# A change to a kernel

A Trainium2 kernel in raw Bass. Each change is traced through the code before it is run; then its result is given, and at the end why.

## The inputs

From the reference program:

~~~python
kernel_name = 'mk_conv_seq_d2_conv_nchw384_r4_2826e3'
~~~

The reference program's inputs, by name, type and shape:

~~~text
x: float32 [16, 96, 56, 56]
L0_conv_dw_w: float32 [96, 1, 7, 7]
L0_conv_dw_b: float32 [96]
L0_conv_ln_w: float32 [96]
L0_conv_ln_b: float32 [96]
L0_conv_w1: float32 [96, 384]
L0_conv_b1: float32 [384]
L0_conv_grn_gamma: float32 [384]
L0_conv_grn_beta: float32 [384]
L0_conv_w2: float32 [384, 96]
L0_conv_b2: float32 [96]
L1_conv_weight: float32 [96, 1, 3, 3]
L1_conv_bias: float32 [96]
~~~

## The kernel

This version passes the check below. Parts that the changes do not touch are left out, as marked.

~~~python
from contextlib import ExitStack
import numpy as np
import concourse.bass as bass
from concourse import mybir
ALU = mybir.AluOpType
ACT = mybir.ActivationFunctionType
AX = mybir.AxisListType
F32 = mybir.dt.float32
F32R = mybir.dt.float32r
BF16 = mybir.dt.bfloat16
I32 = mybir.dt.int32
U32 = mybir.dt.uint32
NIMG, C, H, W = 16, 96, 56, 56
HID = 4 * C
HW = H * W
PAIR = 2 * W
NPAIR = H // 2
JP = NPAIR + 1
CB = 4
RUN = 4 * W
NRUN = H // 4
CR = CB * NRUN
CM = 2 * CR
NI2 = NIMG // 2
IG = 4
G = NIMG // IG
NBATCH = C // CB
NBODY = NBATCH // 2
HALO = 2
SLOTS = NPAIR + 2 * HALO
NPIX = NIMG * NPAIR
NCOL = NIMG * JP
LSTEP = 64
TW = 2 * LSTEP
LPAD = LSTEP
CH = 448
NCH = HW // CH
MT = HID // 128
FIX = 65536.0
AHEAD = ((0, 1), (2,), (3,), ())
LN_EPS = 1e-6
GRN_EPS = 1e-6
SQ_SPLIT = 4
SQ_WIDE = SQ_SPLIT * CH
Z_USES = ((NCH + 1) // 2, NCH // 2)
LEAD = 2
def need(eng, sem, value):
    if isinstance(value, int) and value <= 0:
        return
    eng.wait_ge(sem, value)
def forwards(v, n):
    (part, (bank, _), (step, _)) = v.ap
    return bass.AP(tensor=v.tensor, offset=v.offset + W - 1,
                   ap=[part, [W, n], [bank, 2], [-1, W]])
def z_slot(p, t):
    return 2 * p + t % 2
def build(nc, x, dw_w, dw_b, ln_w, ln_b, w1, b1, grn_gamma, grn_beta, w2, b2, cw, cb, out):
    y_dram = nc.dram_tensor("y_scratch", (NIMG, C, H, W), F32)
    z_dram = nc.dram_tensor("z_scratch", (NIMG, C, H, W), F32)
    st_dram = nc.dram_tensor("stats_scratch", (NIMG, HW), F32)
    KA, KC = 4, 2
    lines_a = nc.dram_tensor("lines_a", (LPAD + C * TW * KA + TW + LPAD,), F32)
    lines_c = nc.dram_tensor("lines_c", (LPAD + C * TW * KC + TW + LPAD,), BF16)
    with ExitStack() as ctx:
        def sb(name, shape, dt=F32):
            return ctx.enter_context(nc.sbuf_tensor(name, shape, dt))
        def sem(name):
            return ctx.enter_context(nc.semaphore(name))
        ident = sb("ident", [128, 128])
        ones = sb("ones", [128, 128])
        halves = sb("halves", [128, MT])
        bias_a = sb("bias_a", [TW, C])
        bias_c = sb("bias_c", [TW, C])
        rk = sb("rk", [TW, C])
        ck = sb("ck", [TW, C])
# ... lines 76 to 93 left out
        gnx = sb("gnx", [128, MT])
        gsc = sb("gsc", [128, MT])
        ARENA, ARENA_R = 28672, 18816
# ... lines 97 to 111 left out
        conv, conv_r = Carve(arena, ARENA), Carve(arena_r, ARENA_R)
# ... lines 113 to 119 left out
        ost = conv(CM, 2, NI2, RUN)
        m2 = conv(TW, NPIX)
        dev = conv(TW, NPIX)
        dsq = conv(TW, 2, NPIX)
        rstd = conv(TW, NPIX)
        var = conv(TW, NPIX)
        root = conv(TW, NPIX)
        rstd_in = conv(TW, NPIX)
        res1 = conv(IG * NPAIR, G * PAIR)
        wa = conv(C, 49)
        wc = conv(C, 9)
        wc1 = conv(C, 9)
# ... lines 132 to 141 left out
        mlp, mlp_r = Carve(arena, ARENA), Carve(arena_r, ARENA_R)
        yraw = mlp_r(C, 2, HW).bitcast(F32)
        rb = mlp_r(C, 2, HW).bitcast(F32)
        yh = mlp_r(C, HW)
        yl = mlp_r(C, HW)
        hid0 = mlp(128, MT, HW)
        ct = mlp(C, 2, CH)
        xr = mlp(C, HW)
        rt = mlp(C, 2, CH).bitcast(I32)
        zt = mlp(C, 4, CH)
        sqd = mlp(128, SQ_WIDE // 2).bitcast(BF16)
        hid = [hid0, mlp(128, MT, HW)]
        BANK = 512
        psum = ctx.enter_context(nc.psum_tensor("psum", [128, 8, BANK], F32))
        bank = [psum[:, i, :] for i in range(8)]
        p_in, p_conv = bank[0:2], bank[2:4]
        p_back = {"a": [psum[:, 4:6, :]], "c": [psum[:, 4:6, :], psum[:, 6:8, :]]}
        mean = bank[6][:, 0:NPIX]
        p_stat = psum[:, 0:2, :]
        p_h, p_o = bank[0:3], bank[6:8]
        vt = [b[0:C, 0:CH] for b in bank[3:5]]
        dt = bank[5][0:C, 0:CH]
# ... lines 164 to 167 left out
        consts = sem("consts")
        prep = sem("prep")
# ... lines 170 to 176 left out
        stages = {k: {n: sem(f"{k}_{n}") for n in ("x0", "x1", "t0", "t1", "st0", "st1", "th", "tl", "tin", "xh", "xt",
                                                   "conv", "yt", "ytd", "back", "out")} for k in "ac"}
        wel = sem("wel")
        tables_turn = sem("tables_turn")
        m2_done = sem("m2_done")
        c_early = sem("c_early")
        var_ready = sem("var_ready")
        root_ready = sem("root_ready")
        stat_in = sem("stat_in")
        stat_t = sem("stat_t")
        stat_rows = sem("stat_rows")
        stat_out = sem("stat_out")
        y_in = [sem("y_in0"), sem("y_in1")]
        x_in = [sem(f"x_in{t}") for t in range(NCH)]
        r_in = [sem("r_in0"), sem("r_in1")]
        r_first = sem("r_first")
        t_in = [[sem(f"t_in{p}_{t}") for t in range(NCH)] for p in range(2)]
        scale_done = sem("scale_done")
        yh_ready = sem("yh_ready")
# ... lines 196 to 211 left out
        def tile_group(v, p, s, h):
            return v[:, p, :, HALO + h:HALO + NPAIR:2, IG * s:IG * s + IG]
        def bank_group(s, h):
            return p_in[s % 2][0:PAIR, IG * CR * h:IG * CR * (h + 1)].rearrange("p (i c m) -> p c m i", i=IG, c=CB)
# ... lines 216 to 218 left out
        def evicted(eng, S, b, s):
            if S is stages["a"]:
                need(eng, S["yt"], CB * b + s + 1)
            elif s == CB - 1:
                need(eng, S["ytd"], b + 1)
            else:
                need(eng, S["yt"], (CB - 1) * b + s + 1)
        def bodies(eng, body, peeled=1):
            for it in range(peeled):
                body(it, it == 0, False)
            with eng.Fori(peeled, NBODY - 1) as it:
                body(it, False, False)
            body(NBODY - 1, False, True)
        def steps(eng, step):
            step(0, 0)
            step(1, 1)
            step(2, 0)
            with eng.Fori(1, (NIMG - 2) // 2) as q:
                step(2 * q + 1, 1)
                step(2 * q + 2, 0)
            step(NIMG - 1, 1)
            step(NIMG, 0)
        x_v = x.rearrange("b c h w -> b c (h w)")
        y_v = y_dram.ap().rearrange("b c h w -> b c (h w)")
        z_v = z_dram.ap().rearrange("b c h w -> b c (h w)")
        out_v = out.rearrange("b c h w -> b c (h w)")
        NSMALL = 11
        block = ctx.enter_context(nc.Block())
        @block.sync
        def _(sp):
# ... lines 249 to 254 left out
            def store_lines(lines, made, zrow, kt):
                end = LPAD + C * TW * kt
                sp.dma_start(lines.ap()[LPAD:end].rearrange("(c n) -> c n", c=C), made).then_inc(lines_out, 16)
                sp.dma_start(lines.ap()[0:LPAD].rearrange("(o n) -> o n", o=1), zrow[:, 0:LPAD]).then_inc(lines_out, 16)
                sp.dma_start(lines.ap()[end:end + TW + LPAD].rearrange("(o n) -> o n", o=1), zrow).then_inc(lines_out, 16)
# ... lines 260 to 273 left out
            def conv_transfers(S, src, dst, tables):
                runs_of = dst.rearrange("(i g) c (m t) -> g (c m) i t", g=2, t=RUN)
                def store(b, s):
                    sp.wait_ge(S["out"], G * b + G)
                    for g in range(2):
                        sp.dma_start(runs_of[g][bass.ds(b * CR, CR)], ost[CR * g:CR * g + CR, s, :, :]).then_inc(S[f"st{s}"], 16)
                def body(it, first, last):
                    for s in range(2):
                        b = 2 * it + s
                        if not (last and s == 1):
                            need(sp, S["tin"], G * b)
                            load_rows(S, src, b + 1, 1 - s)
                            tables(b + 1, 1 - s)
                        if not (isinstance(b, int) and b < 2):
                            store(b - 2, s)
                bodies(sp, body, 2)
                for b in range(NBATCH - 2, NBATCH):
                    store(b, b % 2)
            for k in range(CB):
                for r in range(2):
                    shifted = bass.AP(tensor=lines_a, offset=k * (KA * TW) + LPAD + r * LSTEP - (W - 1), ap=[[1, W], [1, KA * TW]])
                    sp.dma_start(toep[W * r:W * r + W, 0, k, :], shifted).then_inc(t_first[k], 16)
            conv_transfers(stages["a"], x_v, y_v, tables_a)
            sp.wait_ge(lines_made, 2)
            store_lines(lines_c, lcb, zrow.bitcast(BF16)[:, 0:TW + LPAD], KC)
            for s in range(2):
                sp.wait_ge(stages["a"][f"st{s}"], 32 * NBODY)
            sp.wait_ge(lines_out, 6 * 16)
            def load_y(i, p):
                sp.dma_start(yraw[:, p, :], y_v[i]).then_inc(y_in[p], 16)
            def load_next(i, p, t):
                need(sp, scale_done, NCH * (i - 2) + t + 1)
                cols = slice(CH * t, CH * t + CH)
                sp.dma_start(yraw[:, p, cols], y_v[i][:, cols]).then_inc(t_in[p][t], 16)
                sp.dma_start(rb[:, p, cols], st_dram.ap().rearrange("(i o) t -> i o t", o=1)[i][:, cols].to_broadcast([C, CH])).then_inc(t_in[p][t], 16)
            def load_x(i, t):
                need(sp, v_ready, NCH * (i - 1) + t + 1)
                sp.dma_start(xr[:, CH * t:CH * t + CH], x_v[i][:, CH * t:CH * t + CH]).then_inc(x_in[t], 16)
            def store_z(i, p, t):
                sp.wait_ge(z_ready, NCH * i + t + 1)
                sp.dma_start(z_v[i][:, CH * t:CH * t + CH], zt[:, z_slot(p, t), :]).then_inc(z_out[z_slot(p, t)], 16)
            def step(i, p, more_y=True, more_x=True):
                for t in range(NCH):
                    if more_y:
                        load_next(i + 2, p, t)
                    store_z(i - 1, 1 - p, t)
                    if more_x:
                        load_x(i, t)
            load_y(0, 0)
            sp.wait_ge(r_in[0], 16)
            load_y(1, 1)
            for t in range(NCH):
                load_x(0, t)
            for t in range(NCH):
                load_next(2, 0, t)
            step(1, 1)
            step(2, 0)
# ... lines 331 to 336 left out
            def first_rows(i0, i1, done):
                rows_of = z_v.rearrange("(i g) c (m t) -> g (c m) i t", g=2, t=RUN)
                for g in range(2):
                    sp.dma_start(xin[CR * g:CR * g + CR, 0, i0:i1, :], rows_of[g][0:CR][:, i0:i1]).then_inc(done, 16)
# ... lines 341 to 346 left out
            for k in range(4):
                sp.wait_ge(z_out[k], 16 * Z_USES[k % 2] * NIMG // 2)
            first_rows(NI2 - 1, NI2, stages["c"]["x0"])
            conv_transfers(stages["c"], z_v, out_v, tables_c)
            for s in range(2):
                sp.wait_ge(stages["c"][f"st{s}"], 32 * NBODY)
        @block.gpsimd
        def _(pool):
            pool.memset(ident[:, :], 0.0).then_inc(prep, 1)
            pool.iota(rk[:, :].bitcast(I32), pattern=[[1, C]], base=1, channel_multiplier=0).then_inc(prep, 1)
            pool.memset(ones[:, :], 1.0).then_inc(consts, 1)
            pool.memset(halves[:, :], 0.5).then_inc(prep, 1)
            pool.wait_ge(prep, 3)
            pool.affine_select(out=ident[:, :], in_=ident[:, :], compare_op=ALU.not_equal, fill=1.0,
                               base=0, pattern=[[-1, 128]], channel_multiplier=1).then_inc(consts, 1)
            pool.wait_ge(consts, 2)
            A = stages["a"]
            pool.wait_ge(halo, 1)
            def table_low(b, s, p):
                pool.wait_ge(A["th"], CB * b + s + 1)
                need(pool, A["conv"], CB * (b - 2) + s + 1)
                pool.tensor_tensor(toep_l[:, p, s, :], toep[:, p, s, :], toep_h[:, p, s, :].bitcast(F32), ALU.subtract).then_inc(A["tl"], 1)
            for s in range(CB):
                table_low(0, s, 0)
            def add(it, first, last):
                for k in range(2 * CB):
# ... lines 373 to 375 left out
                    if not (last and p == 1):
                        for q in AHEAD[s]:
                            table_low(b + 1, q, 1 - p)
                    pool.wait_ge(wel, 3 * n + 3)
                    need(pool, m2_done, n)
                    pool.tensor_tensor(m2, m2, dsq[:, k % 2, :], ALU.add).then_inc(m2_done, 1)
            bodies(pool, add)
            pool.wait_ge(stages["a"]["conv"], C)
            def low(i, p, t):
                n = NCH * i + t
                pool.wait_ge(yh_ready, n + 1)
                need(pool, h_done, MT * (n + 1 - NCH))
                pool.tensor_tensor(yl[:, CH * t:CH * t + CH], ct[:, (t + p) % 2, :], yh[:, CH * t:CH * t + CH].bitcast(F32),
                                   ALU.subtract).then_inc(yn_ready, 1)
            def step(i, p):
                fixed = isinstance(i, int)
                for t in range(NCH):
                    if t == NCH - 1 and not (fixed and i == NIMG):
                        pool.wait_ge(ss_ready, i + 1)
                        pool.tensor_tensor(gx[:, :], ss3[:, :], halves[:, :], ALU.pow).then_inc(gx_ready, 1)
                    if not (fixed and i >= NIMG - 1):
                        low(i + 1, 1 - p, t)
# ... lines 398 to 404 left out
            S = stages["c"]
# ... lines 406 to 415 left out
        def _(pe):
# ... lines 417 to 426 left out
            def conv_stage(S, kt, slot0, parts, between=None):
# ... lines 428 to 464 left out
                def back_waits(b, s):
                    if s == 0:
                        if S is stages["c"]:
                            evicted(pe, S, b, CB - 2)
                        evicted(pe, S, b, CB - 1)
                    need(pe, S["out"], G * b + s + 1 - len(outs))
                    if between and isinstance(b, int) and (b, s) == (0, 1):
                        pe.wait_ge(b1_made, 2)
                def back(b, s, p):
                    for n in range(IG):
                        i, h = divmod(n, 2)
                        i += IG // 2 * s
                        for r in range(2):
                            q = LSTEP * (1 - r)
                            mm = nc.tensor.transpose(outs[s % len(outs)][0:CM, 1 - r, W * n:W * n + W],
                                                     yt[q:q + W, p, i, (h + 1 - r) % 2].rearrange("p g m -> p (g m)"),
                                                     ident[q:q + W, q:q + W])
                    mm.then_inc(S["back"], 1)
# ... lines 483 to 495 left out
                                back(b - 1, s, 1 - p)
                bodies(pe, body)
                for s in range(G):
                    back_waits(NBATCH - 1, s)
                    back(NBATCH - 1, s, 1)
            conv_stage(stages["a"], KA, 0, ((toep_h, xt_h), (toep_h, xt_l), (toep_l, xt_h)), bias_products)
            pe.wait_ge(stages["a"]["out"], C)
            pe.wait_ge(stat_in, 1)
            for g in range(G):
                for r in range(2):
                    a = LSTEP * (1 - r)
                    mm = nc.tensor.transpose(p_stat[0:IG * NPAIR, 1 - r, W * g:W * g + W],
                                             rstd_in[a:a + W, IG * NPAIR * g:IG * NPAIR * (g + 1)], ident[a:a + W, a:a + W])
            mm.then_inc(stat_t, 1)
            def up(i, p, t):
                pe.wait_ge(yn_ready, NCH * i + t + 1)
                for m in range(MT):
                    need(pe, gelu_done, MT * (NCH * i + t) + m + 1 - MT)
                    w, cols = slice(128 * m, 128 * m + 128), slice(CH * t, CH * t + CH)
                    nc.tensor.matmul(p_h[m][:, 0:CH], w1h[:, w], yh[:, cols], start=True, stop=False)
                    nc.tensor.matmul(p_h[m][:, 0:CH], w1h[:, w], yl[:, cols], start=False, stop=False)
                    nc.tensor.matmul(p_h[m][:, 0:CH], w1l[:, w], yh[:, cols], start=False, stop=True).then_inc(h_done, 1)
            def down(i, p, t):
                if t == 0:
                    pe.wait_ge(w2_ready, i + 1)
                need(pe, v_ready, NCH * i + t - 1)
                k = (t + p) % 2
                for m in range(MT):
                    mm = nc.tensor.matmul(p_o[k][0:C, 0:CH], w2s[:, p, m, :], hid[p][:, m, CH * t:CH * t + CH],
                                          start=(m == 0), stop=(m == MT - 1))
                mm.then_inc(o_done, 1)
            def step(i, p):
                fixed = isinstance(i, int)
                head, tail = fixed and i == 0, fixed and i == NIMG
                for t in range(NCH + LEAD):
                    if t < NCH and not tail:
                        up(i, p, t)
                    if t == 0 and not head:
                        pe.wait_ge(gx_ready, i)
                        need(pe, v_ready, NCH * (i - 1) - 1)
                        nc.tensor.matmul(p_grn[1 - p], ones[:, :], gx[:, :], start=True, stop=True).then_inc(gsum_done, 1)
                    if t >= LEAD and not head:
                        down(i - 1, 1 - p, t - LEAD)
            steps(pe, step)
            conv_stage(stages["c"], KC, 1, ((toep_h, xt_h), (toep_h, xt_l)))
        @block.scalar
        def _(act):
            for dst, src in ((wc, cw.rearrange("c o h w -> c (o h w)")),
# ... lines 544 to 552 left out
                             (b2c[:, :], b2.rearrange("(p o) -> p o", o=1))):
                act.dma_start(dst, src, allow_slow_non_contiguous=True).then_inc(small_in, 16)
            act.wait_ge(halo, 1)
            def conv_stage(S, bias, scale, rows_too):
                def xt_copy(b, s, p):
                    act.wait_ge(S["tin"], G * b + s + 1)
                    if s == 0:
                        need(act, S["conv"], CB * (b - 1))
                    for h in range(2):
                        ins = nc.scalar.activation(tile_group(xt_h, p, s, h), bank_group(s, h), ACT.Identity)
                    ins.then_inc(S["xh"], 1)
                def yt_copy(b, s, p):
                    n = CB * b + s
                    act.wait_ge(S["conv"], n + 1)
                    if isinstance(b, int) and b == 0 and rows_too:
                        act.wait_ge(small_in, 16 * NSMALL)
                    if s == 0:
                        need(act, S["back"], G * (b - 1))
                    if S is stages["a"]:
                        need(act, wel, 3 * (n - 2 * CB) + 1)
                    cols = p_conv[s % 2][:, 0:NCOL].rearrange("p (j i g) -> p i g j", i=NI2, g=2)
                    to = yt[:, p].rearrange("p i q g (c m) -> p q i g c m", c=CB)[:, :, :, :, s, :]
                    for part, q, shift in ((slice(0, TW), 1, 0), (slice(0, LSTEP), 0, 0), (slice(LSTEP, TW), 0, 1)):
                        j = q + 2 * shift
                        ins = nc.scalar.activation(to[part, q], cols[part, :, :, j:j + 2 * NRUN - 1:2], ACT.Identity,
                                                   bias=bias[part, bass.ds(n, 1)], scale=scale)
                    ins.then_inc(S["yt"], 1)
                outs = p_back["a" if S is stages["a"] else "c"]
                def out_copy(b, s, p):
                    act.wait_ge(S["back"], G * b + s + 1)
                    if s == 0:
                        need(act, S[f"st{p}"], 16 * (b - p))
                    nc.scalar.activation(rows_group(p, s), forwards(outs[s % len(outs)][0:CM], IG), ACT.Identity).then_inc(S["out"], 1)
                def table_high(b, s, p):
                    if isinstance(b, int) and b == 0:
                        act.wait_ge(t_first[s], 32)
                    elif s == 0:
                        act.wait_ge(S[f"t{p}"], 16 * (b - p) + 32 * p)
                    need(act, S["conv"], CB * (b - 2) + s + 1)
                    nc.scalar.activation(toep_h[:, p, s, :], toep[:, p, s, :], ACT.Identity).then_inc(S["th"], 1)
                for s in range(G):
                    xt_copy(0, s, 0)
                if rows_too:
                    for s in range(CB):
                        table_high(0, s, 0)
                def body(it, first, last):
                    for p in range(2):
                        b = 2 * it + p
                        for s in range(G):
                            if not (last and p == 1):
                                for q in AHEAD[s]:
                                    xt_copy(b + 1, q, 1 - p)
                                    if rows_too:
                                        table_high(b + 1, q, 1 - p)
                            if rows_too or s < CB - 1:
                                yt_copy(b, s, p)
                            if rows_too and not (first and p == 0):
                                out_copy(b - 1, s, 1 - p)
                bodies(act, body)
                if rows_too:
                    for s in range(G):
                        out_copy(NBATCH - 1, s, 1)
            conv_stage(stages["a"], bias_a, 1.0, True)
            def squares(i, p, m, part):
                t0, t1 = ((0, SQ_SPLIT), (SQ_SPLIT, NCH))[part]
                act.wait_ge(gelu_done, MT * (NCH * i + t1 - 1) + m + 1)
                need(act, sq_act, 2 * MT * i + MT * part + m)
                nc.scalar.activation(sqd[:, 0:CH * (t1 - t0)], hid[p][:, m, CH * t0:CH * t1], ACT.Square,
                                     accum_out=ss[:, p, m, part:part + 1]).then_inc(sq_act, 1)
            def with_constant(i, t):
                cols = slice(CH * t, CH * t + CH)
                act.wait_ge(x_in[t], 16 * i + 16)
                nc.scalar.activation(xr[:, cols], xr[:, cols], ACT.Identity, bias=cvec[:, 0:1], scale=FIX).then_inc(xc_ready, 1)
            act.wait_ge(var_ready, 1)
            nc.scalar.activation(root, var, ACT.Sqrt).then_inc(root_ready, 1)
            act.wait_ge(stat_rows, 1)
            act.dma_start(st_dram.ap().rearrange("(g i) (m t) -> (i m) g t", i=IG, t=PAIR),
                          res1.rearrange("p (g t) -> p g t", g=G)).then_inc(stat_out, 16)
            act.wait_ge(stat_out, 16)
            first = st_dram.ap().rearrange("(i o) t -> i o t", o=1)
            act.dma_start(rb[:, 0, 0:CH], first[0][:, 0:CH].to_broadcast([C, CH])).then_inc(r_first, 16)
            act.dma_start(rb[:, 0, CH:HW], first[0][:, CH:HW].to_broadcast([C, HW - CH])).then_inc(r_in[0], 16)
            act.dma_start(rb[:, 1, :], first[1].to_broadcast([C, HW])).then_inc(r_in[1], 16)
            def step(i, p):
                fixed = isinstance(i, int)
                tail = fixed and i == NIMG
                need(act, o_done, NCH * (i - 1))
                for t in range(NCH):
                    if not (fixed and i == 0):
                        with_constant(i - 1, t)
                    if tail:
                        continue
                    for m in range(MT):
                        n = MT * (NCH * i + t) + m
                        act.wait_ge(h_done, n + 1)
                        nc.scalar.activation(hid[p][:, m, CH * t:CH * t + CH], p_h[m][:, 0:CH], ACT.Gelu, bias=b1g[:, m:m + 1]).then_inc(gelu_done, 1)
                    if SQ_SPLIT <= t:
                        squares(i, p, t - SQ_SPLIT, 0)
                if not tail:
                    for m in range(MT):
                        squares(i, p, m, 1)
# ... lines 654 to 657 left out
        def _(dve):
            chain = [0]
            def link(ins):
                chain[0] += 1
                ins.then_inc(dve_chain, 1)
                dve.wait_ge(dve_chain, chain[0])
# ... lines 664 to 717 left out
            A = stages["a"]
            def runs(v):
                return v.rearrange("p (a m) -> p a m", m=NRUN)
# ... lines 721 to 726 left out
            def conv_stage(S, update, first_thing=None, between=None):
                for s in range(G):
                    low_part(S, 0, s, 0)
                if first_thing:
                    first_thing()
                def body(it, first, last):
                    for p in range(2):
                        b = 2 * it + p
                        if between and first and p == 1:
                            between()
                        for s in range(G):
                            if not (last and p == 1):
                                for q in AHEAD[s]:
                                    low_part(S, b + 1, q, 1 - p)
                            update(b, s, p)
                bodies(dve, body)
            def update(b, s, p):
                n = CB * b + s
                dve.wait_ge(A["yt"], n + 1)
                need(dve, wel, 3 * n)
                dve.tensor_tensor(runs(dev), yt[:, p].rearrange("p i q g (c m) -> p (i q g) c m", c=CB)[:, :, s], runs(mean), ALU.subtract).then_inc(wel, 1)
                dve.wait_ge(wel, 3 * n + 1)
                dve.scalar_tensor_tensor(out=mean, in0=dev, scalar=rk[:, bass.ds(n, 1)], in1=mean, op0=ALU.mult, op1=ALU.add).then_inc(wel, 1)
                need(dve, m2_done, n - 1)
                dve.scalar_tensor_tensor(out=dsq[:, s % 2, :], in0=dev, scalar=ck[:, bass.ds(n, 1)], in1=dev, op0=ALU.mult, op1=ALU.mult).then_inc(wel, 1)
            conv_stage(A, update, setup, finish_setup)
            dve.wait_ge(wel, 3 * C)
            dve.wait_ge(m2_done, C)
            dve.tensor_scalar(var, m2, 1.0 / C, LN_EPS, ALU.mult, ALU.add).then_inc(var_ready, 1)
            def in_order(to, v):
                to = to.rearrange("p (i g m h) -> p h i g m", i=NI2, g=2, h=2)
                v = v.rearrange("p (i q g m) -> p q i g m", i=NI2, q=2, g=2)
                for second in range(2):
                    part = slice(LSTEP * second, LSTEP * second + LSTEP)
                    for h in range(2):
                        ins = dve.tensor_copy(to[part, h], v[part, (h + second) % 2])
                return ins
            dve.wait_ge(root_ready, 1)
            link(dve.reciprocal(rstd, root))
            link(dve.tensor_tensor(dsq[:, 0, :], rstd, rstd, ALU.mult))
            link(dve.tensor_tensor(dsq[:, 0, :], dsq[:, 0, :], var, ALU.mult))
            link(dve.tensor_scalar(dsq[:, 0, :], dsq[:, 0, :], -0.5, 1.5, ALU.mult, ALU.add))
            link(dve.tensor_tensor(rstd, rstd, dsq[:, 0, :], ALU.mult))
            in_order(rstd_in, rstd).then_inc(stat_in, 1)
            dve.wait_ge(stat_t, 1)
            dve.tensor_copy(res1.rearrange("p (g h w) -> p g h w", g=G, h=2), forwards(p_stat[0:IG * NPAIR], G)).then_inc(stat_rows, 1)
            def scale(i, p, t):
                if isinstance(i, int) and i < 2:
                    if t == 0:
                        dve.wait_ge(y_in[p], 16)
                    if i == 0 and t == 0:
                        dve.wait_ge(r_first, 16)
                    else:
                        dve.wait_ge(r_in[p], 16)
                else:
                    dve.wait_ge(t_in[p][t], 16 * (i - p))
                need(dve, yn_ready, NCH * i + t - 1)
                k = (t + p) % 2
                dve.tensor_tensor(ct[:, k, :], yraw[:, p, CH * t:CH * t + CH], rb[:, p, CH * t:CH * t + CH], ALU.mult).then_inc(scale_done, 1)
            def high(i, p, t):
                dve.wait_ge(scale_done, NCH * i + t + 1)
                need(dve, h_done, MT * (NCH * (i - 1) + t + 1))
                dve.tensor_copy(yh[:, CH * t:CH * t + CH], ct[:, (t + p) % 2, :]).then_inc(yh_ready, 1)
            def normalise(i, p, t):
                for stage in (scale, high):
                    stage(i, p, t)
            def grn_sums(i, p):
                dve.wait_ge(sq_act, 2 * MT * (i + 1))
                dve.tensor_reduce(ss3[:, :], ss[:, p, :, :], AX.X, ALU.add).then_inc(ss_ready, 1)
            def grn_scale(i, p):
                n = 5 * i
                dve.wait_ge(gsum_done, i + 1)
                dve.tensor_reduce(gsum[:, :], p_grn[p], AX.X, ALU.add).then_inc(grn_step, 1)
                dve.wait_ge(grn_step, n + 1)
                dve.tensor_scalar(gden[:, :], gsum[:, :], 1.0 / HID, GRN_EPS, ALU.mult, ALU.add).then_inc(grn_step, 1)
                dve.wait_ge(grn_step, n + 2)
                dve.reciprocal(grec[:, :], gden[:, :]).then_inc(grn_step, 1)
                dve.wait_ge(grn_step, n + 3)
                dve.scalar_tensor_tensor(out=gnx[:, :], in0=gx[:, :], scalar=grec[:, 0:1], in1=gam[:, :], op0=ALU.mult, op1=ALU.mult).then_inc(grn_step, 1)
                dve.wait_ge(grn_step, n + 4)
                dve.tensor_scalar(gsc[:, :], gnx[:, :], FIX, FIX, ALU.mult, ALU.add).then_inc(grn_step, 1)
                dve.wait_ge(grn_step, n + 5)
                for m in range(MT):
                    ins = dve.tensor_scalar(w2s[:, p, m, :], w2r[:, m, :], gsc[:, m:m + 1], None, ALU.mult)
                ins.then_inc(w2_ready, 1)
# ... lines 812 to 830 left out
            def step(i, p):
                fixed = isinstance(i, int)
                head, tail = fixed and i == 0, fixed and i == NIMG
                ahead = not (fixed and i >= NIMG - 1)
                if head:
                    for t in range(1, NCH):
                        normalise(0, 0, t)
                    for t in range(NCH):
                        if t == NCH - 1:
                            grn_sums(i, p)
                        normalise(1, 1, t)
                    return
                grn_scale(i - 1, 1 - p)
                if not (fixed and i == 1):
                    for stage in (residual, nearest, above, floor_of):
                        stage(i - 2, p, NCH - 1)
                for t in range(NCH):
                    if t == NCH - 1 and not tail:
                        grn_sums(i, p)
                    for norm, rnd in ((scale, residual), (high, nearest), (None, above), (None, floor_of)):
                        if norm and ahead:
                            norm(i + 1, 1 - p, t)
                        if t > 0:
                            rnd(i - 1, 1 - p, t - 1)
                if tail:
                    for stage in (residual, nearest, above, floor_of):
                        stage(i - 1, 1 - p, NCH - 1)
            normalise(0, 0, 0)
            steps(dve, step)
            S = stages["c"]
            def out_copy(b, s, p):
                dve.wait_ge(S["back"], G * b + s + 1)
                if s == 0:
                    need(dve, S[f"st{p}"], 16 * (b - p))
                dve.tensor_copy(rows_group(p, s), forwards(p_back["c"][s % 2][0:CM], IG)).then_inc(S["out"], 1)
# ... lines 866 to 885 left out
_INS = ["x", "L0_conv_dw_w", "L0_conv_dw_b", "L0_conv_ln_w", "L0_conv_ln_b", "L0_conv_w1", "L0_conv_b1",
        "L0_conv_grn_gamma", "L0_conv_grn_beta", "L0_conv_w2", "L0_conv_b2", "L1_conv_weight", "L1_conv_bias"]
def kernel(**inputs):
# ... lines 889 to 894 left out
    for name in _INS:
        a = _np.ascontiguousarray(inputs[name])
        arrays[f"in_{name}_dram"] = a
        args.append(nc.dram_tensor(f"in_{name}_dram", a.shape, _mybir.dt.from_np(a.dtype), kind="ExternalInput").ap())
    args.append(nc.dram_tensor("out_0_dram", (NIMG, C, H, W), F32, kind="ExternalOutput").ap())
# ... lines 900 to 903 left out
~~~

## The check

Each version is built for the chip and then run in the instruction-level simulator with its race detector on. The run must end, and the outputs must be finite and agree with the reference within bounds. A version can fail by a data race, a semaphore race, a deadlock, NaN or inf, wrong values, a read of memory that it has not written, or a refusal by the build. The simulator fills memory that was never written with NaN and refuses most reads of bytes that still belong to an earlier tile.

## Change 1, to the kernel above

~~~diff
--- before.py
+++ after.py
@@ -44,6 +44,8 @@
 SQ_WIDE = SQ_SPLIT * CH
 Z_USES = ((NCH + 1) // 2, NCH // 2)
 LEAD = 2
+EARLY = 2 * NPAIR
+LATE = NBATCH - 3
 def need(eng, sem, value):
     if isinstance(value, int) and value <= 0:
         return
@@ -68,6 +70,7 @@
             return ctx.enter_context(nc.semaphore(name))
         ident = sb("ident", [128, 128])
         ones = sb("ones", [128, 128])
+        rev = sb("rev", [128, W])
         halves = sb("halves", [128, MT])
         bias_a = sb("bias_a", [TW, C])
         bias_c = sb("bias_c", [TW, C])
@@ -121,11 +124,6 @@
         m2 = conv(TW, NPIX)
         dev = conv(TW, NPIX)
         dsq = conv(TW, 2, NPIX)
-        rstd = conv(TW, NPIX)
-        var = conv(TW, NPIX)
-        root = conv(TW, NPIX)
-        rstd_in = conv(TW, NPIX)
-        res1 = conv(IG * NPAIR, G * PAIR)
         wa = conv(C, 49)
         wc = conv(C, 9)
         wc1 = conv(C, 9)
@@ -145,19 +143,25 @@
         yh = mlp_r(C, HW)
         yl = mlp_r(C, HW)
         hid0 = mlp(128, MT, HW)
-        ct = mlp(C, 2, CH)
         xr = mlp(C, HW)
         rt = mlp(C, 2, CH).bitcast(I32)
         zt = mlp(C, 4, CH)
         sqd = mlp(128, SQ_WIDE // 2).bitcast(BF16)
         hid = [hid0, mlp(128, MT, HW)]
+        y0 = hid[1][0:C, MT - 1, :]
+        ct = mlp(C, 2, CH)
+        rstd, var, root, rstd_in, newton, res1 = [conv(TW, NPIX) for _ in range(6)]
+        res1 = res1[0:IG * NPAIR, :]
+        assert conv.at <= mlp.at - 2 * CH - HW
         BANK = 512
         psum = ctx.enter_context(nc.psum_tensor("psum", [128, 8, BANK], F32))
         bank = [psum[:, i, :] for i in range(8)]
         p_in, p_conv = bank[0:2], bank[2:4]
         p_back = {"a": [psum[:, 4:6, :]], "c": [psum[:, 4:6, :], psum[:, 6:8, :]]}
         mean = bank[6][:, 0:NPIX]
-        p_stat = psum[:, 0:2, :]
+        p_stat = bank[5]
+        p_spread = [psum[0:C, 6:8, 0:CH // 2], psum[0:C, 3:5, 0:CH // 2]]
+        p_last = [psum[:, 4:6, :], psum[:, 0:2, :]]
         p_h, p_o = bank[0:3], bank[6:8]
         vt = [b[0:C, 0:CH] for b in bank[3:5]]
         dt = bank[5][0:C, 0:CH]
@@ -186,10 +190,11 @@
         stat_t = sem("stat_t")
         stat_rows = sem("stat_rows")
         stat_out = sem("stat_out")
-        y_in = [sem("y_in0"), sem("y_in1")]
+        y1_in = sem("y1_in")
         x_in = [sem(f"x_in{t}") for t in range(NCH)]
-        r_in = [sem("r_in0"), sem("r_in1")]
-        r_first = sem("r_first")
+        y0_in = sem("y0_in")
+        first_ready = sem("first_ready")
+        spread_done = sem("spread_done")
         t_in = [[sem(f"t_in{p}_{t}") for t in range(NCH)] for p in range(2)]
         scale_done = sem("scale_done")
         yh_ready = sem("yh_ready")
@@ -287,20 +292,29 @@
                         if not (isinstance(b, int) and b < 2):
                             store(b - 2, s)
                 bodies(sp, body, 2)
-                for b in range(NBATCH - 2, NBATCH):
-                    store(b, b % 2)
+                return store
             for k in range(CB):
                 for r in range(2):
                     shifted = bass.AP(tensor=lines_a, offset=k * (KA * TW) + LPAD + r * LSTEP - (W - 1), ap=[[1, W], [1, KA * TW]])
                     sp.dma_start(toep[W * r:W * r + W, 0, k, :], shifted).then_inc(t_first[k], 16)
-            conv_transfers(stages["a"], x_v, y_v, tables_a)
+            store_y = conv_transfers(stages["a"], x_v, y_v, tables_a)
             sp.wait_ge(lines_made, 2)
             store_lines(lines_c, lcb, zrow.bitcast(BF16)[:, 0:TW + LPAD], KC)
+            def first_y(b):
+                sp.wait_ge(stages["a"]["out"], G * b + 1)
+                for k in range(CB):
+                    c = CB * b + k
+                    sp.dma_start(y0[c:c + 1, :].rearrange("o (m t) -> o m t", t=RUN),
+                                 ost[CR // CB * k:CR // CB * (k + 1), b % 2, 0, :]).then_inc(y0_in, 16)
+            sp.wait_ge(stages["a"]["st0"], 32 * (LATE // 2 + LATE % 2))
+            sp.wait_ge(stages["a"]["st1"], 32 * (LATE // 2))
+            sp.dma_start(y0[0:CB * LATE, :], y_v[0][0:CB * LATE]).then_inc(y0_in, 16)
+            for b in range(LATE, NBATCH):
+                first_y(b)
+                store_y(b, b % 2)
             for s in range(2):
                 sp.wait_ge(stages["a"][f"st{s}"], 32 * NBODY)
             sp.wait_ge(lines_out, 6 * 16)
-            def load_y(i, p):
-                sp.dma_start(yraw[:, p, :], y_v[i]).then_inc(y_in[p], 16)
             def load_next(i, p, t):
                 need(sp, scale_done, NCH * (i - 2) + t + 1)
                 cols = slice(CH * t, CH * t + CH)
@@ -319,11 +333,13 @@
                     store_z(i - 1, 1 - p, t)
                     if more_x:
                         load_x(i, t)
-            load_y(0, 0)
-            sp.wait_ge(r_in[0], 16)
-            load_y(1, 1)
+            sp.dma_start(yraw[:, 1, :], y_v[1]).then_inc(y1_in, 16)
             for t in range(NCH):
                 load_x(0, t)
+            sp.wait_ge(stat_rows, 1)
+            sp.dma_start(st_dram.ap().rearrange("(g i) (m t) -> (i m) g t", i=IG, t=PAIR),
+                         res1.rearrange("p (g t) -> p g t", g=G)).then_inc(stat_out, 16)
+            sp.wait_ge(stat_out, 16)
             for t in range(NCH):
                 load_next(2, 0, t)
             step(1, 1)
@@ -347,7 +363,9 @@
             for k in range(4):
                 sp.wait_ge(z_out[k], 16 * Z_USES[k % 2] * NIMG // 2)
             first_rows(NI2 - 1, NI2, stages["c"]["x0"])
-            conv_transfers(stages["c"], z_v, out_v, tables_c)
+            store_out = conv_transfers(stages["c"], z_v, out_v, tables_c)
+            for b in range(NBATCH - 2, NBATCH):
+                store_out(b, b % 2)
             for s in range(2):
                 sp.wait_ge(stages["c"][f"st{s}"], 32 * NBODY)
         @block.gpsimd
@@ -356,10 +374,14 @@
             pool.iota(rk[:, :].bitcast(I32), pattern=[[1, C]], base=1, channel_multiplier=0).then_inc(prep, 1)
             pool.memset(ones[:, :], 1.0).then_inc(consts, 1)
             pool.memset(halves[:, :], 0.5).then_inc(prep, 1)
-            pool.wait_ge(prep, 3)
+            pool.memset(rev[:, :], 0.0).then_inc(prep, 1)
+            pool.wait_ge(prep, 4)
             pool.affine_select(out=ident[:, :], in_=ident[:, :], compare_op=ALU.not_equal, fill=1.0,
                                base=0, pattern=[[-1, 128]], channel_multiplier=1).then_inc(consts, 1)
-            pool.wait_ge(consts, 2)
+            for k in range(2):
+                pool.affine_select(out=rev[:, :], in_=rev[:, :], compare_op=ALU.not_equal, fill=1.0,
+                                   base=-(W - 1) - LSTEP * k, pattern=[[1, W]], channel_multiplier=1).then_inc(consts, 1)
+                pool.wait_ge(consts, 3 + k)
             A = stages["a"]
             pool.wait_ge(halo, 1)
             def table_low(b, s, p):
@@ -378,7 +400,8 @@
                             table_low(b + 1, q, 1 - p)
                     pool.wait_ge(wel, 3 * n + 3)
                     need(pool, m2_done, n)
-                    pool.tensor_tensor(m2, m2, dsq[:, k % 2, :], ALU.add).then_inc(m2_done, 1)
+                    cols = slice(EARLY, NPIX) if last and k == 2 * CB - 1 else slice(0, NPIX)
+                    pool.tensor_tensor(m2[:, cols], m2[:, cols], dsq[:, k % 2, cols], ALU.add).then_inc(m2_done, 1)
             bodies(pool, add)
             pool.wait_ge(stages["a"]["conv"], C)
             def low(i, p, t):
@@ -470,7 +493,7 @@
                     need(pe, S["out"], G * b + s + 1 - len(outs))
                     if between and isinstance(b, int) and (b, s) == (0, 1):
                         pe.wait_ge(b1_made, 2)
-                def back(b, s, p):
+                def back(b, s, p, outs=outs):
                     for n in range(IG):
                         i, h = divmod(n, 2)
                         i += IG // 2 * s
@@ -496,17 +519,37 @@
                                 back(b - 1, s, 1 - p)
                 bodies(pe, body)
                 for s in range(G):
-                    back_waits(NBATCH - 1, s)
-                    back(NBATCH - 1, s, 1)
+                    if S is stages["c"]:
+                        back_waits(NBATCH - 1, s)
+                        back(NBATCH - 1, s, 1)
+                    else:
+                        if s == 0:
+                            evicted(pe, S, NBATCH - 1, CB - 1)
+                        pe.wait_ge(S["out"], G * (NBATCH - 1) + max(s - 1, 0))
+                        back(NBATCH - 1, s, 1, p_last)
             conv_stage(stages["a"], KA, 0, ((toep_h, xt_h), (toep_h, xt_l), (toep_l, xt_h)), bias_products)
-            pe.wait_ge(stages["a"]["out"], C)
-            pe.wait_ge(stat_in, 1)
-            for g in range(G):
-                for r in range(2):
-                    a = LSTEP * (1 - r)
-                    mm = nc.tensor.transpose(p_stat[0:IG * NPAIR, 1 - r, W * g:W * g + W],
-                                             rstd_in[a:a + W, IG * NPAIR * g:IG * NPAIR * (g + 1)], ident[a:a + W, a:a + W])
-            mm.then_inc(stat_t, 1)
+            pe.wait_ge(consts, 4)
+            pe.wait_ge(first_ready, 1)
+            def spread(i, t):
+                n = NCH * i + t
+                to = p_spread[n % 2]
+                if n == 1:
+                    pe.wait_ge(stages["a"]["out"], C)
+                need(pe, scale_done, n - 1)
+                for k in range(4):
+                    m, h = 2 * t + k // 2, k % 2
+                    for half in range(2):
+                        at = 2 * NRUN * ((h + half) % 2) + NRUN * i + m
+                        rows = slice(LSTEP * half, LSTEP * half + W)
+                        mm = nc.tensor.matmul(to[:, half, W * k:W * k + W], rstd[rows, at:at + 1].to_broadcast([W, C]), rev[rows, :],
+                                              start=True, stop=True)
+                mm.then_inc(spread_done, 1)
+            def stat_rows_out():
+                pe.wait_ge(stat_in, 1)
+                for g in range(G):
+                    mm = nc.tensor.transpose(p_stat[0:IG * NPAIR, TW * g:TW * g + TW],
+                                             rstd_in[:, IG * NPAIR * g:IG * NPAIR * (g + 1)], ident[:, :])
+                mm.then_inc(stat_t, 1)
             def up(i, p, t):
                 pe.wait_ge(yn_ready, NCH * i + t + 1)
                 for m in range(MT):
@@ -530,12 +573,22 @@
                 for t in range(NCH + LEAD):
                     if t < NCH and not tail:
                         up(i, p, t)
+                    if head and t < NCH:
+                        spread(*divmod(t + 2, NCH))
                     if t == 0 and not head:
                         pe.wait_ge(gx_ready, i)
+                        if fixed and i == 1:
+                            pe.wait_ge(scale_done, 2 * NCH)
                         need(pe, v_ready, NCH * (i - 1) - 1)
                         nc.tensor.matmul(p_grn[1 - p], ones[:, :], gx[:, :], start=True, stop=True).then_inc(gsum_done, 1)
                     if t >= LEAD and not head:
                         down(i - 1, 1 - p, t - LEAD)
+                if head:
+                    for t in range(2, NCH):
+                        spread(1, t)
+                    stat_rows_out()
+            for t in range(2):
+                spread(0, t)
             steps(pe, step)
             conv_stage(stages["c"], KC, 1, ((toep_h, xt_h), (toep_h, xt_l)))
         @block.scalar
@@ -553,6 +606,8 @@
                              (b2c[:, :], b2.rearrange("(p o) -> p o", o=1))):
                 act.dma_start(dst, src, allow_slow_non_contiguous=True).then_inc(small_in, 16)
             act.wait_ge(halo, 1)
+            act.wait_ge(prep, 3)
+            nc.scalar.activation(gnx[:, :], halves[:, :], ACT.Sqrt)
             def conv_stage(S, bias, scale, rows_too):
                 def xt_copy(b, s, p):
                     act.wait_ge(S["tin"], G * b + s + 1)
@@ -578,7 +633,7 @@
                                                    bias=bias[part, bass.ds(n, 1)], scale=scale)
                     ins.then_inc(S["yt"], 1)
                 outs = p_back["a" if S is stages["a"] else "c"]
-                def out_copy(b, s, p):
+                def out_copy(b, s, p, outs=outs):
                     act.wait_ge(S["back"], G * b + s + 1)
                     if s == 0:
                         need(act, S[f"st{p}"], 16 * (b - p))
@@ -611,7 +666,10 @@
                 bodies(act, body)
                 if rows_too:
                     for s in range(G):
-                        out_copy(NBATCH - 1, s, 1)
+                        if s == 1:
+                            act.wait_ge(var_ready, 1)
+                            nc.scalar.activation(root[:, 0:EARLY], var[:, 0:EARLY], ACT.Sqrt).then_inc(root_ready, 1)
+                        out_copy(NBATCH - 1, s, 1, p_last)
             conv_stage(stages["a"], bias_a, 1.0, True)
             def squares(i, p, m, part):
                 t0, t1 = ((0, SQ_SPLIT), (SQ_SPLIT, NCH))[part]
@@ -623,20 +681,14 @@
                 cols = slice(CH * t, CH * t + CH)
                 act.wait_ge(x_in[t], 16 * i + 16)
                 nc.scalar.activation(xr[:, cols], xr[:, cols], ACT.Identity, bias=cvec[:, 0:1], scale=FIX).then_inc(xc_ready, 1)
-            act.wait_ge(var_ready, 1)
-            nc.scalar.activation(root, var, ACT.Sqrt).then_inc(root_ready, 1)
-            act.wait_ge(stat_rows, 1)
-            act.dma_start(st_dram.ap().rearrange("(g i) (m t) -> (i m) g t", i=IG, t=PAIR),
-                          res1.rearrange("p (g t) -> p g t", g=G)).then_inc(stat_out, 16)
-            act.wait_ge(stat_out, 16)
-            first = st_dram.ap().rearrange("(i o) t -> i o t", o=1)
-            act.dma_start(rb[:, 0, 0:CH], first[0][:, 0:CH].to_broadcast([C, CH])).then_inc(r_first, 16)
-            act.dma_start(rb[:, 0, CH:HW], first[0][:, CH:HW].to_broadcast([C, HW - CH])).then_inc(r_in[0], 16)
-            act.dma_start(rb[:, 1, :], first[1].to_broadcast([C, HW])).then_inc(r_in[1], 16)
+            act.wait_ge(var_ready, 2)
+            nc.scalar.activation(root[:, EARLY:NPIX], var[:, EARLY:NPIX], ACT.Sqrt).then_inc(root_ready, 1)
             def step(i, p):
                 fixed = isinstance(i, int)
                 tail = fixed and i == NIMG
                 need(act, o_done, NCH * (i - 1))
+                if fixed and i == 1:
+                    act.wait_ge(stat_out, 16)
                 for t in range(NCH):
                     if not (fixed and i == 0):
                         with_constant(i - 1, t)
@@ -746,13 +798,25 @@
                 need(dve, wel, 3 * n)
                 dve.tensor_tensor(runs(dev), yt[:, p].rearrange("p i q g (c m) -> p (i q g) c m", c=CB)[:, :, s], runs(mean), ALU.subtract).then_inc(wel, 1)
                 dve.wait_ge(wel, 3 * n + 1)
-                dve.scalar_tensor_tensor(out=mean, in0=dev, scalar=rk[:, bass.ds(n, 1)], in1=mean, op0=ALU.mult, op1=ALU.add).then_inc(wel, 1)
+                final = isinstance(n, int) and n == C - 1
+                if not final:
+                    dve.scalar_tensor_tensor(out=mean, in0=dev, scalar=rk[:, bass.ds(n, 1)], in1=mean, op0=ALU.mult, op1=ALU.add).then_inc(wel, 1)
                 need(dve, m2_done, n - 1)
-                dve.scalar_tensor_tensor(out=dsq[:, s % 2, :], in0=dev, scalar=ck[:, bass.ds(n, 1)], in1=dev, op0=ALU.mult, op1=ALU.mult).then_inc(wel, 1)
+                dve.scalar_tensor_tensor(out=dsq[:, s % 2, :], in0=dev, scalar=ck[:, bass.ds(n, 1)], in1=dev, op0=ALU.mult, op1=ALU.mult).then_inc(wel, 2 if final else 1)
             conv_stage(A, update, setup, finish_setup)
             dve.wait_ge(wel, 3 * C)
-            dve.wait_ge(m2_done, C)
-            dve.tensor_scalar(var, m2, 1.0 / C, LN_EPS, ALU.mult, ALU.add).then_inc(var_ready, 1)
+            dve.wait_ge(m2_done, C - 1)
+            early = slice(0, EARLY)
+            link(dve.tensor_tensor(m2[:, early], m2[:, early], dsq[:, (CB - 1) % 2, early], ALU.add))
+            dve.tensor_scalar(var[:, early], m2[:, early], 1.0 / C, LN_EPS, ALU.mult, ALU.add).then_inc(var_ready, 1)
+            def inverse(cols):
+                link(dve.reciprocal(rstd[:, cols], root[:, cols]))
+            def refine_square(cols):
+                link(dve.tensor_tensor(newton[:, cols], rstd[:, cols], rstd[:, cols], ALU.mult))
+                link(dve.tensor_tensor(newton[:, cols], newton[:, cols], var[:, cols], ALU.mult))
+            def refine(cols):
+                link(dve.tensor_scalar(newton[:, cols], newton[:, cols], -0.5, 1.5, ALU.mult, ALU.add))
+                return dve.tensor_tensor(rstd[:, cols], rstd[:, cols], newton[:, cols], ALU.mult)
             def in_order(to, v):
                 to = to.rearrange("p (i g m h) -> p h i g m", i=NI2, g=2, h=2)
                 v = v.rearrange("p (i q g m) -> p q i g m", i=NI2, q=2, g=2)
@@ -762,27 +826,49 @@
                         ins = dve.tensor_copy(to[part, h], v[part, (h + second) % 2])
                 return ins
             dve.wait_ge(root_ready, 1)
-            link(dve.reciprocal(rstd, root))
-            link(dve.tensor_tensor(dsq[:, 0, :], rstd, rstd, ALU.mult))
-            link(dve.tensor_tensor(dsq[:, 0, :], dsq[:, 0, :], var, ALU.mult))
-            link(dve.tensor_scalar(dsq[:, 0, :], dsq[:, 0, :], -0.5, 1.5, ALU.mult, ALU.add))
-            link(dve.tensor_tensor(rstd, rstd, dsq[:, 0, :], ALU.mult))
-            in_order(rstd_in, rstd).then_inc(stat_in, 1)
-            dve.wait_ge(stat_t, 1)
-            dve.tensor_copy(res1.rearrange("p (g h w) -> p g h w", g=G, h=2), forwards(p_stat[0:IG * NPAIR], G)).then_inc(stat_rows, 1)
+            inverse(early)
+            refine_square(early)
+            refine(early).then_inc(first_ready, 1)
+            dve.wait_ge(m2_done, C)
+            dve.tensor_scalar(var[:, EARLY:NPIX], m2[:, EARLY:NPIX], 1.0 / C, LN_EPS, ALU.mult, ALU.add).then_inc(var_ready, 1)
+            def other_images(k):
+                middle = (EARLY + NPIX) // 2
+                if k == 0:
+                    dve.wait_ge(root_ready, 2)
+                    inverse(slice(EARLY, middle))
+                elif k == 1:
+                    inverse(slice(middle, NPIX))
+                elif k == 2:
+                    refine_square(slice(EARLY, NPIX))
+                elif k == 3:
+                    link(refine(slice(EARLY, NPIX)))
+                elif k == 4:
+                    in_order(rstd_in, rstd).then_inc(stat_in, 1)
+            def statistics_out():
+                dve.wait_ge(stat_t, 1)
+                turned = p_stat[0:IG * NPAIR, :]
+                turned = bass.AP(tensor=turned.tensor, offset=turned.offset + W - 1, ap=[turned.ap[0], [TW, G], [LSTEP, 2], [-1, W]])
+                dve.tensor_copy(res1.rearrange("p (g h w) -> p g h w", g=G, h=2), turned).then_inc(stat_rows, 1)
             def scale(i, p, t):
+                cols = slice(CH * t, CH * t + CH)
+                values, inverse_std = yraw[:, p, cols], rb[:, p, cols]
                 if isinstance(i, int) and i < 2:
-                    if t == 0:
-                        dve.wait_ge(y_in[p], 16)
-                    if i == 0 and t == 0:
-                        dve.wait_ge(r_first, 16)
+                    dve.wait_ge(spread_done, NCH * i + t + 1)
+                    if i == 0:
+                        dve.wait_ge(y0_in, 16 * (CB * (NBATCH - LATE) + 1))
+                        values = y0[:, cols]
                     else:
-                        dve.wait_ge(r_in[p], 16)
+                        dve.wait_ge(y1_in, 16)
+                    values = values.rearrange("c (j u x) -> c j u x", u=2, x=W)
+                    inverse_std = p_spread[(NCH * i + t) % 2].rearrange("c u (j x) -> c j u x", x=W)
                 else:
                     dve.wait_ge(t_in[p][t], 16 * (i - p))
                 need(dve, yn_ready, NCH * i + t - 1)
                 k = (t + p) % 2
-                dve.tensor_tensor(ct[:, k, :], yraw[:, p, CH * t:CH * t + CH], rb[:, p, CH * t:CH * t + CH], ALU.mult).then_inc(scale_done, 1)
+                to = ct[:, k, :]
+                if isinstance(i, int) and i < 2:
+                    to = to.rearrange("c (j u x) -> c j u x", u=2, x=W)
+                dve.tensor_tensor(to, values, inverse_std, ALU.mult).then_inc(scale_done, 1)
             def high(i, p, t):
                 dve.wait_ge(scale_done, NCH * i + t + 1)
                 need(dve, h_done, MT * (NCH * (i - 1) + t + 1))
@@ -835,10 +921,11 @@
                 if head:
                     for t in range(1, NCH):
                         normalise(0, 0, t)
+                        other_images(t - 1)
                     for t in range(NCH):
-                        if t == NCH - 1:
-                            grn_sums(i, p)
                         normalise(1, 1, t)
+                    statistics_out()
+                    grn_sums(i, p)
                     return
                 grn_scale(i - 1, 1 - p)
                 if not (fixed and i == 1):
~~~

### Trace

1. Hunks in order.
- `EARLY = 56`, `LATE = NBATCH - 3`: with `NBATCH = 24`, `LATE = 21`.
- `rev` [128, 56]: a new table filled by GpSimd.
- Carve: `ct` moves behind `hid[1]`, `y0` aliases `hid[1][0:C, 2, :]`, and six statistics tiles go last in `conv`.
- PSUM: `p_stat` is bank 5, `p_spread` banks 6-7 and 3-4, `p_last` banks 4-5 and 0-1.
- Semaphores: `y1_in`, `y0_in`, `first_ready` and `spread_done` replace `y_in`, `r_in` and `r_first`.
- SP: `conv_transfers` returns `store`; `first_y` and `store_y` run over `range(LATE, NBATCH)`; `st_dram` is now stored from SP.
- GpSimd: `prep` 4, `consts` 4, shorter last `m2` add.
- PE: `p_last`, `spread`, `stat_rows_out`. ACT: a warming Sqrt, split root, `stat_out` wait.
- DVE: split statistics, scale from PSUM.

2. Space. The mlp carve is 9408 + 3136 + 896 + 1792 + 896 + 9408 + 896 = 26432 of 28672 words. `y0` occupies 22400..25536, and `assert conv.at <= mlp.at - 2 * CH - HW` demands that `conv` end by 22400. Lines 113-119 and 132-141 are left out, so the `conv` total cannot be formed. The assert keeps `y0` and `ct` clear of the conv tiles.

3. `rev`. The selects hit `row + x = 55` and `row + x = 119`. The second waits `consts` 3, after the first; PE waits `consts` 4. Both row ranges of `rev` are therefore written before `spread`. The ACT warm-up waits `prep` 3 while `prep` now has four producers, but GpSimd alone issues these in order. Whether three increments must include `halves` turns on completion across the cores; the wait follows `halo`, whose producer is in left-out code. This stays a small doubt.

4. PE tail of stage a. For b = 23: s = 0 waits `out` 92, s = 1 waits 92, s = 2 waits 93, s = 3 waits 94. `p_last[0]` is reused at s = 2 after out_copy 0 (93), and `p_last[1]` at s = 3 after out_copy 1 (94). ACT holds before s = 1 on `var_ready` 1, which needs DVE and `m2_done` 95; neither waits on that out_copy. No cycle.

5. `spread`. The indices run n = 0, 1 first, then 2..8 in the head loop, then 9..13: fourteen in all. n waits `scale_done` n - 1, exactly the scale that read the same buffer. n = 1 waits `out` 96, so banks 4-5 and 0-1 are free before `up`. `half` picks the bank, so row tiles 0 and 64 write different banks, which the Trainium skill's PSUM page needs, since different row tiles may not write one bank at once. The index `at` stays below 56 and agrees with `in_order`'s (i q g m) layout. The result is reversed by `rev` and viewed as (j u x), so pixels agree.

6. Full transposes read all 128 rows of `rstd_in`. `in_order` writes 64 rows per half, so rows 56-63 are written, from `yt`, which ACT copies on all `TW` rows. `turned` reads column 128g + 64h + 55 - w, inside bank 5's 512 columns. `gx_ready` follows `ss_ready`, which follows `statistics_out` on DVE, so the GRN matmul comes after that read.

7. The SP store schedule. Which batches does `conv_transfers` store itself? `bodies(sp, body, 2)` runs it = 0, 1, then 2..10, then 11. Each body runs `store(b - 2, s)` for b at least 2. At it = 11, b = 22 stores batch 20 and b = 23 stores batch 21. The printed body has no exception for the last trip. The former tail was therefore `range(NBATCH - 2, NBATCH)`, that is 22 and 23.

8. The new tail is `for b in range(LATE, NBATCH)`: 21, 22, 23. Is batch 21 stored twice? The first store is at it = 11, the second at `store_y(21, 1)`. Both write `runs_of[g][84:88]` of `y_dram` from `ost[..., 1, ...]`.
What lies between them on SP? `st0` is awaited to 32 * (10 + 1) = 352, covering even batches to 20. `st1` is awaited to 32 * 10 = 320, covering odd batches only to 19. Then `first_y(21)` waits `out` 85 and `store_y` waits `out` 88, both already true. No wait covers the first store of 21 (`st1` 352).
The Trainium skill's DMA page says that two DMAs through the same engine and queue are not ordered in their writes. The two stores write the same DRAM bytes with nothing ordering them.

9. Is slot 1 still batch 21 when `first_y(21)` and the repeated store read it? ACT's out_copy(23, 0, 1) waits `st1` 16 * 22 = 352, which the first store of batch 21 reaches. ACT may then write `ost[..., 1, ...]` while the DMAs of `first_y(21)` and the second `store_y(21)` still read it. Neither `y0_in` nor the repeated store's increments hold that write back. This is a second unordered pair, SBUF read against write, and could also put batch 23's values in batch 21's rows.

10. Counts. `y0_in` needs 16 * (4 * 3 + 1) = 208, and 1 + 12 DMAs make 208, so nothing hangs. `st1` reaches 13 * 32 = 416 while the end waits 384, so that wait can be met with batch 23's store unfinished. Likewise 352 can be met by a mixture of first and repeated stores. These are semaphore ambiguities that stem from the same extra store.

11. Later overlaps: `hid[1]` is written in step 1 only after ACT waits `stat_out`, which follows every read of `y0`, `rstd` and `res1`. That closes.

12. Weighing. The repeated store of batch 21 happens on every schedule, with no wait between the two writes; it is met as soon as the second is issued. The `ost` overwrite and the ambiguous `st1` waits follow from it. Wrong values would be possible only later. The forecast is a data race on `y_dram` and `ost` slot 1, with a semaphore race as the lesser alternative.

Verdict before the run: it fails with a data race (chance of passing: 4 in 100).

### Result

The version failed with a data race.

~~~text
RaceCondition: Single-core race (core 0)
WRITE(y_scratch) without proper synchronization with prior op WRITE(y_scratch) that updates a_st1 to 336, but this WRITE only waited on a_st1 >= 320. Both are SDMA packets (numbered per (queue, engine) ring, over the whole run, in the order their producers registered them): prior is packets on HWDGE queue of SP (qSPDynamicHW) engines 0,1,2,3,4,5,6,7,8,9,10,11,12,13 (#148 on engine 0); current is packets on HWDGE queue of SP (qSPDynamicHW) engines 0,1,2,3,4,5,6,7,8,9,10,11,12,13 (#158 on engine 0): same ring (engine 0), but no packet from #148 up to (not including) #158 carries DMB or WB, and a [cut]
Prior Instruction I-213 :  SP DMACopy wait:S[a_out]>=88 out=[dt.float32@y_scratch_set+263424:[[224, 56], [602112, 8], [1, 224]]] in=[dt.float32@arena_set+13056:[[28672, 56], [224, 8], [1, 224]]] queue=qSPDynamicHW mode=Copy oob_is_err=True cce_op=AluOpType.bypass single_packet=False ant_dge_precooked=True  update:S[a_st1]+=16
Current Instruction I-228 :  SP DMACopy wait:S[a_out]>=88 out=[dt.float32@y_scratch_set+263424:[[224, 56], [602112, 8], [1, 224]]] in=[dt.float32@arena_set+13056:[[28672, 56], [224, 8], [1, 224]]] queue=qSPDynamicHW mode=Copy oob_is_err=True cce_op=AluOpType.bypass single_packet=False ant_dge_precooked=True  update:S[a_st1]+=16
~~~

## Trying a fix

Steps 7 and 8 found this fault: I-213 and I-228 are batch 21's two stores. The second waited only for `a_st1` >= 320, while the first raises it to 336. `LATE = NBATCH - 3` starts the tail at a batch that `conv_transfers` already stores; it must start at 22.

~~~diff
--- before.py
+++ after.py
@@ -46,5 +46,5 @@
 LEAD = 2
 EARLY = 2 * NPAIR
-LATE = NBATCH - 3
+LATE = NBATCH - 2
 def need(eng, sem, value):
     if isinstance(value, int) and value <= 0:
~~~

`LATE` becomes 22, so the tail stores only 22 and 23. The bulk load takes rows 0 to 87 after `st0` and `st1` reach 352, which covers batches 0 to 21. `y0_in` totals 16 * 9 = 144 on both sides, and `st1` ends at 384. No later batch of stage a reuses the slots that `first_y` reads, and each read precedes that batch's store on its ring. Left-out carve lines or a hidden second fault remain the risk. Chance of passing: 87 in 100.

The patched version passed the check.

The pass confirms that starting the tail at 22 removes the reported race and brought out no second fault; the patched version was not run on a chip. It cures the fault: batch 21 is stored once. It gives up the direct copy of batch 21's image 0 from `ost`, which now comes through the bulk load after that batch's store. Stage c's printed tail already starts at `NBATCH - 2`, so it needs no mending.

## Why change 1 failed

The deciding rule comes from the message and the Trainium skill's DMA page: one ring does not order the writes of two DMAs; a wait for the first one's full completion count does. Before the change no such wait was needed, because the tail began where the last trip of `conv_transfers` ended.

The version was not run on a chip. There the two equal writes alone would be harmless, but the overwrite of `ost` that step 9 describes could change the values if it came before the late reads; the printed code does not show how likely that is.

The trace in hindsight. The forecast before the first run was right. Steps 7 and 8 decided it, by unrolling `bodies(sp, body, 2)` to its last trip and by counting the waits on `st1`.

One detail in step 8 is false: "`runs_of[g][84:88]`". That axis is (c m), so the slice is 1176 to 1232, which is channels 84 to 87.

The further faults of steps 9 and 10 were not reported. The patched version lacks both: batch 21 is not read from `ost` again after its only store, and `st1` ends at 384. Its pass also settles, for the check only, step 3's `prep` doubt. Step 3 left that doubt open. Step 6's GRN ordering follows from printed lines; only whether it is needed depends on the unprinted `p_grn`.

To carry over. When a helper's final stores move into a new tail loop, unroll the helper's last trip to find which batches remain, and check that the loop's start and the semaphore counts derived from it match.
